# A change to a kernel

A Trainium2 kernel in raw Bass. Each change is traced through the code before it is run; then its result is given, and at the end why.

## The inputs

From the reference program:

~~~python
kernel_name = 'mk_sandwich_d2_jaxref_r8_3ded7b'
~~~

The reference program's inputs, by name, type and shape:

~~~text
L0_attn_hidden_states: float32 [4, 1024, 256]
L0_attn_ln_w: float32 [256]
L0_attn_ln_b: float32 [256]
L0_attn_in_proj_w: float32 [1288, 256]
L0_attn_dt_bias: float32 [8]
L0_attn_A_log: float32 [8]
L0_attn_Dp: float32 [8]
L0_attn_norm_w: float32 [512]
L0_attn_out_proj_w: float32 [256, 512]
L0_attn_fc1_w: float32 [1024, 256]
L0_attn_fc1_b: float32 [1024]
L0_attn_fc2_w: float32 [256, 1024]
L0_attn_fc2_b: float32 [256]
L0_ffn_gate_w: float32 [8, 256]
L0_ffn_gate_bias: float32 [8]
L0_ffn_shared_gw: float32 [704, 256]
L0_ffn_shared_dw: float32 [256, 352]
L0_ffn_up_w: float32 [8, 352, 256]
L0_ffn_down_w: float32 [8, 256, 176]
L1_attn_wq: float32 [256, 256]
L1_attn_bq: float32 [256]
L1_attn_wk: float32 [256, 256]
L1_attn_bk: float32 [256]
L1_attn_wv: float32 [256, 256]
L1_attn_bv: float32 [256]
L1_attn_wo: float32 [256, 256]
L1_attn_bo: float32 [256]
L1_ffn_router_weight: float32 [8, 256]
L1_ffn_ws: float32 [8, 1024, 256]
L1_ffn_w2s: float32 [8, 256, 512]
~~~

## The kernel

This version passes the check below. Parts that the changes do not touch are left out, as marked.

~~~python
import concourse.bass as bass
from concourse import mybir
from contextlib import ExitStack
F32 = mybir.dt.float32
F32R = mybir.dt.float32r
BF16 = mybir.dt.bfloat16
I32 = mybir.dt.int32
U32 = mybir.dt.uint32
ALU = mybir.AluOpType
ACT = mybir.ActivationFunctionType
AX = mybir.AxisListType
P = 128
BATCH, SEQ, D = 4, 1024, 256
TOKENS = BATCH * SEQ
TILES = TOKENS // P
GT = 4
GROUP = GT * P
GROUPS = TILES // GT
KD = D // P
EPS = 1e-5
# ... lines 21 to 25 left out
    def sb(self, name, shape, dt=F32):
        return self.ctx.enter_context(self.nc.sbuf_tensor(f"{self.stage}_{name}", shape, dt))
    def pb(self, name, shape, dt=F32):
        return self.ctx.enter_context(self.nc.psum_tensor(f"{self.stage}_{name}", shape, dt))
    def sem(self, name):
        self.sems.append(self.nc.alloc_semaphore(name=f"{self.stage}_{name}"))
        return self.sems[-1]
# ... lines 33 to 35 left out
def chain_of(eng, sem, at=0):
    n = [0]
    def link(ins, wait=True):
        n[0] += 1
        ins.then_inc(sem, 1)
        if wait:
            eng.wait_ge(sem, at + n[0])
    link.n = n
    return link
def wait(eng, sem, value):
    if not isinstance(value, int) or value > 0:
        eng.wait_ge(sem, value)
# ... lines 48 to 57 left out
XBD = CC - CX
FC1_TILES = INTER // P
Z_TILES = D_INNER // P
HALF = (slice(0, 64), slice(64, 128))
# ... lines 62 to 73 stand in the diff
    with ExitStack() as ctx:
        s = Scope(nc, ctx, "mb")
        sb, pb, sem = s.sb, s.pb, s.sem
        N32 = GT * HEADS
# ... lines 78 to 88 left out
        LNW = sb("LNW", [P, KD])
# ... lines 90 to 94 left out
        AH = sb("AH", [P, HEADS])
        NEGA = sb("NEGA", [P, HEADS])
        DSK = sb("DSK", [P, HEADS])
        KEEP = sb("KEEP", [P, GROUPS])
# ... lines 99 to 106 stand in the diff
        RSTD = [sb(f"RSTD{n}", [P, GT]) for n in range(3)]
        XN = sb("XN", [P, GT, D])
        XNB = sb("XNB", [P, GT, D])
        H = sb("H", [P, GT, D])
        HT = sb("HT", [P, KD, GROUP])
# ... lines 112 to 141 left out
        U = sb("U", [P, GT, D])
        UN = sb("UN", [P, GT, D])
# ... lines 144 to 150 left out
        prep = sem("prep")
# ... lines 152 to 154 left out
        vec = sem("vec")
# ... lines 156 to 190 left out
        un_ready = sem("un_ready")
        x_done = sem("x_done")
        z_fill = sem("z_fill")
# ... lines 194 to 206 left out
        assert UNITS % 2 == 0
        seat = {name: u for u, name in enumerate(plan)}
        def read(eng, i, *name):
            u = seat[name]
            wait(eng, pp_read[u % 2], i * (UNITS // 2) + u // 2 + 1)
        def take(eng, i, *name):
# ... lines 213 to 219 stand in the diff
            for dst, src in ((IDENT[:, :], ident_d), (LNW[:, :], ln_w), (LNB[:, :], ln_b),
                             (WIN[:, :, :], w_in.rearrange("(k p) n -> p k n", p=P)),
                             (DTB[:, :], dt_bias), (AH[:, :], a_log)):
                sp.dma_start(dst, src).then_inc(c_first, 16)
            sp.dma_start(X[:, 0, :, :], x_dram[0]).then_inc(x_in, 16)
# ... lines 225 to 231 stand in the diff
                             (WF2[:, :, :], w_fc2.rearrange("(k p) n -> p k n", p=P))):
                sp.dma_start(dst, src).then_inc(c_rest, 16)
            with sp.Fori(1, GROUPS) as i:
# ... lines 235 to 247 stand in the diff
            def moments(src, mv, chain, at, done):
                for c in range(GT):
                    V.bn_stats(STAT[:, c, :], src[c]).then_inc(chain, 1)
                v.wait_ge(chain, at + GT)
                V.memset(PAUSE[:, :], 0.0).then_inc(chain, 1)
                for c in range(GT):
                    V.bn_aggr(mv[:, c, :], STAT[:, c, :]).then_inc(done, 1)
            LN_CHAIN = 2 * (GT + 1)
            def norm_x(j):
                v.wait_ge(x_in, j * 16 + 16)
                moments([X[:, j, c, :] for c in range(GT)], MV[0], ln_vec, j * LN_CHAIN, stats)
            def norm_h(j):
                v.wait_ge(rstd, j * 2 + 1)
                wait(v, xnb_ready, j * 1)
                for c in range(GT):
                    V.tensor_scalar(XN[:, c, :], X[:, j, c, :], MV[0][:, c, 0:1],
                                    RSTD[0][:, c:c + 1], ALU.subtract, ALU.mult
                                    ).then_inc(xn_ready, 1)
                v.wait_ge(xn_ready, j * GT + GT)
                moments([XN[:, c, :] for c in range(GT)], MV[1], ln_vec,
                        j * LN_CHAIN + GT + 1, stats)
            def write_h(j):
                v.wait_ge(rstd, j * 2 + 2)
                for c in range(GT):
                    V.tensor_scalar(H[:, c, :], XN[:, c, :], MV[1][:, c, 0:1],
                                    RSTD[1][:, c:c + 1], ALU.subtract, ALU.mult
# ... lines 274 to 278 left out
            def norm_u(j):
                v.wait_ge(u_rstd, j + 1)
                wait(v, x_done, j * GT)
                for c in range(GT):
                    V.tensor_scalar(UN[:, c, :], U[:, c, :], MV[2][:, c, 0:1],
                                    RSTD[2][:, c:c + 1], ALU.subtract, ALU.mult
                                    ).then_inc(un_ready, 1)
            def body(i, first, last):
# ... lines 287 to 315 left out
                rows = bank[0:64, 2 * N32:2 * N32 + P]
# ... lines 317 to 345 left out
                def carry(c):
# ... lines 347 to 362 left out
                    wait(v, ssq_done, i * GT + c)
# ... lines 364 to 368 left out
                def projected(c):
# ... lines 370 to 372 left out
                    V.scalar_tensor_tensor(
                        out=U[:, c, :], in0=bank[:, 0:D], scalar=RMS[:, c:c + 1],
                        in1=U[:, c, :], op0=ALU.mult, op1=ALU.add).then_inc(done, 1)
# ... lines 376 to 383 left out
                if not last:
# ... lines 385 to 388 left out
                if not last:
# ... lines 390 to 396 left out
                assert link.n[0] == VEC, link.n[0]
            V.memset(MHALF[:, :], -0.5).then_inc(prep, 1)
            V.memset(EPSC[:, :], EPS).then_inc(prep, 1)
# ... lines 400 to 402 left out
            V.memset(EMPTY[:, :, :], 0.0).then_inc(prep, 1)
# ... lines 404 to 406 left out
            V.memset(BT[:, :, :, :], 0.0).then_inc(prep, 1)
            V.memset(SEL[64:, :, :].bitcast(F32), 0.0).then_inc(prep, 1)
            V.memset(SEL2[64:, :, :].bitcast(F32), 0.0).then_inc(prep, 1)
            v.wait_ge(act_prep, 1)
# ... lines 411 to 418 stand in the diff
            V.tensor_copy(SEL2[0:64, :, :].rearrange("p a b -> p (a b)"),
                          ZS[0:64, :, :].rearrange("p a b -> p (a b)")).then_inc(prep, 1)
            for k in range(Z_TILES):
                V.tensor_scalar(WOUT[:, k, :], WOUT[:, k, :], NORMW[:, k:k + 1], None,
                                ALU.mult).then_inc(prep, 1)
            v.wait_ge(prep, PREPARED)
            body(0, True, False)
            with v.Fori(1, GROUPS - 1) as i:
# ... lines 427 to 429 left out
            v.wait_ge(un_ready, GROUPS * GT)
        @block.gpsimd
        def _(g):
            G = nc.gpsimd
            def inverse_std(n, chain, count, done):
                G.tensor_tensor(VE[:, :], MV[n][:, :, 1], EPSC[:, :], ALU.add).then_inc(chain, 1)
                g.wait_ge(chain, count)
                G.tensor_tensor(RSTD[n][:, :], VE[:, :], MHALF[:, :], ALU.pow).then_inc(done, 1)
# ... lines 438 to 441 left out
            def add_x(j):
                x = (lambda c: X[:, j, c, :])
                for c in range(GT):
                    g.wait_ge(un_ready, j * GT + c + 1)
                    G.tensor_tensor(x(c), x(c), UN[:, c, :], ALU.add).then_inc(x_done, 1)
            def body(i, first, last):
# ... lines 448 to 469 left out
                def operands(c):
# ... lines 471 to 481 left out
                    G.tensor_tensor(CTS[c % 2][:, :, :], CT[:, :, c * P:(c + 1) * P],
                                    ECT[:, :, :], ALU.mult).then_inc(cts_done, 1)
# ... lines 484 to 515 left out
            g.wait_ge(prep, PREPARED)
            g.wait_ge(c_rest, C_REST)
# ... lines 518 to 524 left out
            g.wait_ge(x_done, GROUPS * GT)
        @block.scalar
        def _(a):
            A = nc.scalar
            a.wait_ge(c_first, C_FIRST)
            A.activation(AH[:, :], AH[:, :], ACT.Exp).then_inc(act_prep, 1)
            with a.Fori(0, GROUPS) as i:
                link = chain_of(a, scal, i * 2)
                for k in range(KD):
                    bank, done = take(a, i, "T", k)
                    A.activation(HT[:, k, :], bank[:, :], ACT.Identity, bias=LNB[:, k:k + 1],
                                 scale=LNW[:, k:k + 1]).then_inc(done, 1)
                a.wait_ge(prep, PREPARED)
# ... lines 538 to 541 left out
                for m in (1, 3):
                    bank, done = take(a, i, "C", m)
                    A.activation(CT[:, m, :], bank[:, :], ACT.Copy).then_inc(done, 1)
# ... lines 545 to 547 left out
                A.activation(DTL[:, :, :], DTE[:, :, :], ACT.Ln, bias=1.0).then_inc(dt_log, 1)
                for c in range(GT):
                    bank, done = take(a, i, "Z", c)
                    A.activation(ZS[:, c, :], bank[:, :], ACT.Silu).then_inc(done, 1)
# ... lines 552 to 556 left out
                A.activation(EXPS[:, :, :], CAT[:, :, :], ACT.Exp).then_inc(exps_ready, 1)
                def decays(c):
                    a.wait_ge(lb_ready, i * GT + c + 1)
                    wait(a, w_done, i * GT + c)
# ... lines 561 to 566 left out
                    wait(a, cts_done, i * GT + c)
                    A.activation(ECT[:, :, :].rearrange("p m t -> p (m t)"), bank[:, :], ACT.Exp
                                 ).then_inc(done, 1)
                def square_and_turn(c):
                    a.wait_ge(g1_ready, i * GT + c + 1)
                    wait(a, ssq_done, i * GT + c)
# ... lines 573 to 590 left out
        def _(pe):
            T = nc.tensor
            pe.wait_ge(c_first, C_FIRST)
            with pe.Fori(0, GROUPS) as i:
# ... lines 595 to 607 left out
                def before(c):
                    t = slice(c * P, (c + 1) * P)
                    wait(pe, decay_done, i * GT + c)
# ... lines 611 to 630 left out
                    wait(pe, w_done, i * GT + c)
                    for q in range(2):
                        for k in range(KV):
                            at = q * GROUP + k * 2 * P
# ... lines 635 to 637 left out
                def outputs(c):
                    pe.wait_ge(xend_done, i * GT + c + 1)
                    wait(pe, s_done, i * GT + c)
# ... lines 641 to 647 left out
                    wait(pe, y_used, i * GT + c)
# ... lines 649 to 685 left out
                pe.wait_ge(prep, PREPARED)
# ... lines 687 to 693 left out
                pe.wait_ge(c_rest, C_REST)
# ... lines 695 to 715 left out
def route_stage(nc, X, XN, HTA, LOG, w_router, ident_d, weight_loads, w_load, hs):
    with ExitStack() as ctx:
        s = Scope(nc, ctx, f"rt{hs}")
        sb, pb, sem = s.sb, s.pb, s.sem
# ... lines 720 to 722 left out
        STAT = sb("STAT", [P, GT, 6])
        MV = sb("MV", [P, GT, 2])
        VE = sb("VE", [P, GT])
        RSTD = sb("RSTD", [P, GT])
        EPSC = sb("EPSC", [P, GT])
        PAUSE = sb("PAUSE", [P, 1])
        H = sb("H", [P, GT, D])
        HT = sb("HT", [P, KD, GROUP])
# ... lines 731 to 733 left out
        prep = sem("prep")
        vec = sem("vec")
# ... lines 736 to 748 left out
        def _(sp):
            sp.dma_start(IDENT[:, :], ident_d).then_inc(c_load, 16)
            sp.dma_start(WR[:, :, :], w_router.rearrange("(k p) n -> p k n", p=P)
                         ).then_inc(c_load, 16)
            for dst, src in weight_loads:
                sp.dma_start(dst, src).then_inc(w_load, 16)
        @block.vector
        def _(v):
            V = nc.vector
            def moments(j):
                for c in range(GT):
                    V.bn_stats(STAT[:, c, :], X[:, j, c, :]).then_inc(vec, 1)
                v.wait_ge(vec, j * (GT + 1) + GT)
                V.memset(PAUSE[:, :], 0.0).then_inc(vec, 1)
                for c in range(GT):
                    V.bn_aggr(MV[:, c, :], STAT[:, c, :]).then_inc(stats, 1)
            def normed(j):
                v.wait_ge(rstd, j + 1)
                wait(v, xn_kept, j * 1)
                for c in range(GT):
                    V.tensor_scalar(H[:, c, :], X[:, j, c, :], MV[:, c, 0:1],
                                    RSTD[:, c:c + 1], ALU.subtract, ALU.mult
                                    ).then_inc(h_ready, 1)
            def body(i, last):
# ... lines 773 to 775 left out
                if HTA is not None:
                    wait(v, ht_kept, i * 1)
# ... lines 778 to 785 left out
            V.memset(EPSC[:, :], EPS).then_inc(prep, 1)
# ... lines 787 to 816 left out
        def _(a):
            with a.Fori(0, GROUPS) as i:
# ... lines 819 to 824 left out
                nc.scalar.activation(HT[:, 1, :], PP[1][:, :], ACT.Copy).then_inc(ht_act, 1)
# ... lines 826 to 846 left out
def dispatch_stage(nc, XN, HTA, LOG, WT, EXP_OF, SHARED, gate_bias, w_sgate, w_sdown, tri_d,
                   rev_d, tile_d, step_d, slot_d, xs, hs):
    sigmoid = hs > 0
    with ExitStack() as ctx:
        s = Scope(nc, ctx, f"dp{hs}")
        sb, pb, sem = s.sb, s.pb, s.sem
# ... lines 853 to 860 left out
        O = [sb(f"O{n}", te) for n in range(TOPK)]
# ... lines 862 to 886 left out
        vec = sem("vec")
# ... lines 888 to 902 left out
        V = nc.vector
# ... lines 904 to 908 left out
        def _(sp):
            for dst, src in ((TRI, tri_d), (REV, rev_d), (TIDX, tile_d), (STEP, step_d),
                             (GB, gate_bias)):
                sp.dma_start(dst[:, :], src).then_inc(c_load, 16)
            sp.dma_start(SLOT[:, :, :], slot_d).then_inc(c_load, 16)
# ... lines 914 to 939 left out
        def _(v):
# ... lines 941 to 1014 left out
            if hs:
                with v.Fori(0, GROUPS) as i:
                    for m in range(NS):
                        v.wait_ge(sg_ready, i * NS + m + 1)
                        V.tensor_tensor(HS[0:HSC[m], m, :], SG[m % 2][0:HSC[m], :],
                                        PY[m % 2][0:HSC[m], :], ALU.mult).then_inc(hs_ready, 1)
# ... lines 1021 to 1026 left out
        def _(pe):
# ... lines 1028 to 1032 left out
            if hs:
                pe.wait_ge(s_load, 16 * (1 + NS))
                with pe.Fori(0, GROUPS) as i:
                    for m in range(NS):
                        pe.wait_ge(hs_ready, i * NS + max(0, m - 1))
                        for bank, off in ((PY, 0), (PGT, hs)):
                            for k in range(KD):
                                at = off + m * P
# ... lines 1041 to 1055 left out
        def _(g):
            slots = XN[:, :, :, D].rearrange("p g c -> p (g c)").bitcast(I32)
            g.wait_ge(c_load, 96)
            for n in range(TOPK):
                wait(g, scattered, 16 * TILES * n)
# ... lines 1061 to 1068 left out
def expert_stage(nc, EXP_OF, WU, WD, w_load, xs, ys, ident_d, hid):
    with ExitStack() as ctx:
        s = Scope(nc, ctx, f"ex{hid}")
        sb, pb, sem = s.sb, s.pb, s.sem
# ... lines 1073 to 1078 left out
        HT = [sb(f"HT{n}", [P, HC, P]) for n in range(2)]
# ... lines 1080 to 1087 left out
        x_load = [sem(f"x_load{n}") for n in range(AHEAD)]
# ... lines 1089 to 1098 left out
        stored = [sem(f"stored{n}") for n in range(AHEAD)]
# ... lines 1100 to 1104 left out
        def _(sp):
            sp.dma_start(IDENT[:, :], ident_d).then_inc(c_load, 16)
            for n in range(AHEAD):
                sp.dma_start(XG[n][:, :], xs_rounds[0, n]).then_inc(x_load[n], 16)
            with sp.Fori(0, ROUNDS) as i:
                for n in range(AHEAD):
                    sp.wait_ge(stored[n], i * 16 + 16)
                    sp.dma_start(XG[n][:, :], xs_rounds[i + 1, n]).then_inc(x_load[n], 16)
            for n in range(AHEAD):
                sp.wait_ge(x_load[n], 16 * (ROUNDS + 1))
        @block.gpsimd
        def _(g):
# ... lines 1117 to 1128 left out
            g.wait_ge(pause, ETILES + 1)
# ... lines 1130 to 1132 left out
        def _(a):
# ... lines 1134 to 1138 left out
            with a.Fori(0, ROUNDS) as i:
                for n in range(AHEAD):
# ... lines 1141 to 1144 left out
                    nc.scalar.activation(HT[n % 2][0:HP, :, :].rearrange("p c t -> p (c t)"),
                                         PH[0:HP, 0:HC * P], ACT.Copy).then_inc(ht_read, 1)
# ... lines 1147 to 1169 left out
        def _(pe):
            def turn(t, n, loads):
                pe.wait_ge(x_load[n], loads * 16)
                wait(pe, xt_read, t)
# ... lines 1174 to 1183 left out
            def expert(t):
                at = slice(t, t + 1) if isinstance(t, int) else bass.ds(t, 1)
# ... lines 1186 to 1189 left out
            first = expert(0)
# ... lines 1191 to 1194 left out
            with pe.Fori(0, ROUNDS) as i:
                here = expert(i * AHEAD)
                for n in range(AHEAD):
# ... lines 1198 to 1210 left out
                    turn(t + 2, (n + 2) % AHEAD, i + 1 + (n + 2) // AHEAD)
                    pe.wait_ge(ht_read, t + 1)
                    pe.wait_ge(y_read, i * AHEAD + max(0, n - 1))
# ... lines 1214 to 1221 left out
    return chunks, hid // chunks
def combine_stage(nc, X, WT, SHARED, ys, out, hs):
    with ExitStack() as ctx:
        s = Scope(nc, ctx, f"cb{hs}")
# ... lines 1226 to 1237 stand in the diff
        weighted = sem("weighted")
        added = sem("added")
        summed = sem("summed")
        vec = sem("vec")
        var_ready = sem("var_ready")
# ... lines 1243 to 1251 stand in the diff
            with sp.Fori(0, PAIRS) as i:
                for m in range(2):
                    sp.wait_ge(loaded[m], i * 16 * TOPK)
                    for n in range(TOPK):
                        sp.dma_start(GY[:, i * 2 + m, n, :, :], slots[i * 2 + m, :, n, :, :]
                                     ).then_inc(loaded[m], 16)
            for m in range(2):
                sp.wait_ge(loaded[m], PAIRS * 16 * TOPK)
            if out is not None:
                with sp.Fori(0, GROUPS) as i:
                    sp.wait_ge(x_done, i + 1)
                    sp.dma_start(out[i], X[:, i, :, :]).then_inc(stored, 16)
                sp.wait_ge(stored, 16 * GROUPS)
        @block.scalar
        def _(a):
# ... lines 1267 to 1301 stand in the diff
                    v.wait_ge(added, g + 1)
                v.wait_ge(loaded[m], (i + 1) * 16 * TOPK)
                for c in range(GT):
# ... lines 1305 to 1312 stand in the diff
                v.wait_ge(summed, g * GT + GT)
                for c in range(GT):
                    link(V.bn_stats(STAT[:, c, :], U[m][:, c, :]), wait=False)
# ... lines 1316 to 1340 stand in the diff
    tag = f"moe{hs}_"
    HC, HP = hidden_cut(hid)
    with ExitStack() as ctx:
        w_load = Scope(nc, ctx, f"moe{hs}").sem("w_load")
        def keep(name, shape, dt=F32):
            return ctx.enter_context(nc.sbuf_tensor(tag + name, shape, dt))
        WT = keep("WT", [P, TOPK, TILES])
        SHARED = keep("SHARED", [P, GROUPS, GT, D]) if hs else None
        with nc.sbuf_tensor(tag + "EXP_OF", [P, XS_TILES], I32) as EXP_OF, \
# ... lines 1350 to 1355 left out
            with ExitStack() as inner:
                def hold(name, shape):
                    return inner.enter_context(nc.sbuf_tensor(tag + name, shape, F32))
                XN = hold("XN", [P, GROUPS, GT, ROW])
                HTA = hold("HTA", [P, GROUPS, KD, GROUP]) if hs else None
                LOG = hold("LOG", [P, GROUPS, GT, EXPERTS])
                route_stage(nc, X, XN, HTA, LOG, w_router, consts["ident"], loads, w_load, hs)
                dispatch_stage(nc, XN, HTA, LOG, WT, EXP_OF, SHARED, gate_bias, w_sgate,
                               w_sdown, consts["tri"], consts["rev"], consts["tidx"],
                               consts["step"], consts["slot"], xs, hs)
            expert_stage(nc, EXP_OF, WU, WD, w_load, xs, ys, consts["ident"], hid)
        combine_stage(nc, X, WT, SHARED, ys, out, hs)
AH_HEADS, AH_DIM = 16, 16
SCALE = float(D) ** -0.5
AT = SEQ // P
HALVES = SEQ // GROUP
# ... lines 1372 to 1374 left out
SHIFT_ROW = 32
MW = 64 + SHIFT_ROW + 1
def attention_stage(nc, X, wq, bq, wk, bk, wv, bv, wo, bo, ident_d, stack_d, one_row_d):
    with ExitStack() as ctx:
        s = Scope(nc, ctx, "at")
        sb, pb, sem = s.sb, s.pb, s.sem
# ... lines 1381 to 1393 left out
        STAT = sb("STAT", [P, GT, 6])
        MV = sb("MV", [P, GT, 2])
        VE = sb("VE", [P, GT])
        RSTD = sb("RSTD", [P, GT])
        EPSC = sb("EPSC", [P, GT])
        PAUSE = sb("PAUSE", [P, 1])
        H = sb("H", [P, GT, D])
        HT = sb("HT", [P, KD, GROUP])
# ... lines 1402 to 1406 left out
        KS = sb("KS", [P, AH_HEADS, SEQ], F32R)
# ... lines 1408 to 1418 left out
        U = H
        STAGE = VS[:, :, :].rearrange("p a b -> p (a b)")[:, 0:4 * GROUP]
        UN = HT[:, :, :].rearrange("p k (a d) -> p (k a) d", d=D)
        NR, NM = 4, 3
        RING = [pb(f"RING{n}", [P, GROUP]) for n in range(NR)]
        MRING = [pb(f"MRING{n}", [P, GROUP]) for n in range(NM)]
        PO = pb("PO", [P, GROUP])
        c_load = sem("c_load")
        prep = sem("prep")
        vec = sem("vec")
        gps = sem("gps")
        stats = sem("stats")
        rstd = sem("rstd")
        h_ready = sem("h_ready")
        r_full = sem("r_full")
        r_vec = sem("r_vec")
# ... lines 1435 to 1442 left out
        x_done = sem("x_done")
# ... lines 1444 to 1474 left out
        def _(sp):
# ... lines 1476 to 1481 left out
                     (STAGE, stack_d.rearrange("p a b -> p (a b)")))
            for dst, src in loads:
                sp.dma_start(dst, src).then_inc(c_load, 16)
            sp.wait_ge(c_load, 16 * len(loads))
        CLOAD = 16 * 11
        @block.gpsimd
        def _(g):
            g.wait_ge(prep, 2)
            with g.Fori(0, BATCH) as i:
                for n in range(2 * HALVES):
                    at = i * 2 * HALVES + n
                    g.wait_ge(stats, at * GT + GT)
                    nc.gpsimd.tensor_tensor(VE[:, :], MV[:, :, 1], EPSC[:, :], ALU.add
                                            ).then_inc(gps, 1)
                    g.wait_ge(gps, at + 1)
                    nc.gpsimd.tensor_tensor(RSTD[:, :], VE[:, :], MHALF[:, :], ALU.pow
# ... lines 1498 to 1500 left out
        def _(v):
            V = nc.vector
            V.memset(MHALF[:, :], -0.5).then_inc(prep, 1)
            V.memset(EPSC[:, :], EPS).then_inc(prep, 1)
            V.memset(MP[:, :, :, :].bitcast(F32), 0.0).then_inc(prep, 1)
            V.memset(PO[:, :], 0.0).then_inc(prep, 1)
            for h in range(2):
                V.memset(KS[HALF[1 - h], h::2, :].bitcast(F32), 0.0).then_inc(prep, 1)
            v.wait_ge(c_load, CLOAD)
            V.tensor_copy(STACK[:, :, :, :].rearrange("p a b c -> p (a b c)"),
                          STAGE).then_inc(prep, 1)
            V.tensor_copy(IDENTR[:, :], IDENT[:, :]).then_inc(prep, 1)
            V.tensor_scalar(BQ[:, :], BQ[:, :], SCALE, None, ALU.mult).then_inc(prep, 1)
            v.wait_ge(prep, 9)
            PER = 2 * HALVES * (GT + 1) + QUADS * HALVES + HALVES
            with v.Fori(0, BATCH) as i:
                link = chain_of(v, vec, i * PER)
                m_at = [0]
                def take(name):
                    u, who, _ = seat[name]
# ... lines 1521 to 1526 left out
                def normed(src, dst, n, done):
                    for c in range(GT):
                        link(V.bn_stats(STAT[:, c, :], src[c]), wait=False)
                    v.wait_ge(vec, i * PER + link.n[0])
                    link(V.memset(PAUSE[:, :], 0.0), wait=False)
                    for c in range(GT):
                        V.bn_aggr(MV[:, c, :], STAT[:, c, :]).then_inc(stats, 1)
                    v.wait_ge(rstd, i * 2 * HALVES + n + 1)
                    for c in range(GT):
                        ins = V.tensor_scalar(dst[:, c, :], src[c], MV[:, c, 0:1],
                                              RSTD[:, c:c + 1], ALU.subtract, ALU.mult)
                        if done is not None:
                            ins.then_inc(done, 1)
                    return ins
                for g in range(HALVES):
                    normed([X[:, i * HALVES + g, c, :] for c in range(GT)], H, g, h_ready)
# ... lines 1543 to 1575 left out
                def shifts(quad):
                    v.wait_ge(m_read, i * NMU + m_at[0])
                    for j in range(4):
                        at = SHIFT_ROW + 64 * (j % 2)
# ... lines 1580 to 1587 left out
                def normalise(quad, g):
# ... lines 1589 to 1592 left out
                    V.tensor_tensor(out.rearrange("p t (j d) -> p t j d", j=4),
                                    o[:, :, :, 0:AH_DIM],
                                    RS[:, :, :].unsqueeze(3).to_broadcast([P, GT, 4, AH_DIM]),
                                    ALU.mult).then_inc(r_vec, 1)
# ... lines 1597 to 1611 left out
                for g in range(HALVES):
                    for c in range(GT):
                        bank = take(("Y", g * GT + c))
                        V.tensor_tensor(U[:, c, :], bank[:, 0:D], BO[:, :], ALU.add
                                        ).then_inc(r_vec, 1)
                    wait_read(v, i, seat[("Y", g * GT + GT - 1)][0])
                    link(normed([U[:, c, :] for c in range(GT)], UN, HALVES + g, None))
                    x = X[:, i * HALVES + g, :, :]
                    V.tensor_tensor(x, x, UN[:, :, :], ALU.add).then_inc(x_done, 1)
# ... lines 1621 to 1623 left out
                        V.tensor_copy(RS[:, 0, 0:1], MHALF[:, 0:1]).then_inc(r_vec, 1)
                        v.wait_ge(r_vec, i * readers["v"] + seat[name][2])
                v.wait_ge(x_done, i * HALVES + HALVES)
                assert m_at[0] == NMU
                assert link.n[0] == PER, link.n[0]
        @block.scalar
        def _(a):
            a.wait_ge(prep, 9)
            with a.Fori(0, BATCH) as i:
                def take(name):
                    u, who, _ = seat[name]
                    a.wait_ge(r_full, i * NUNITS + u + 1)
                    return RING[u % NR]
                for g in range(HALVES):
                    nc.scalar.activation(HT[:, 1, :], take(("T", g, 1))[:, :], ACT.Copy
                                         ).then_inc(r_act, 1)
                    for n in range(2):
                        wait_read(a, i, seat[("F", g, n, KD - 1)][0])
                        nc.scalar.activation(HI[n][:, :, :], F[n][:, :, :], ACT.Copy
                                             ).then_inc(hi_ready, 1)
                    for n in range(2):
                        for c in range(1, PAIRED, 2):
                            bank = take(("ST", g, n, c))
                            cols = slice(g * GROUP, (g + 1) * GROUP)
                            if n:
                                for h, r in enumerate(HALF):
                                    ins = nc.scalar.activation(KS[r, 2 * c + h, cols], bank[r, :],
                                                               ACT.Identity,
                                                               bias=ONE_ROW[r, 0:1])
                            else:
                                ins = nc.scalar.activation(QS[:, c, cols], bank[:, :], ACT.Copy)
                            ins.then_inc(r_act, 1)
                for quad in range(QUADS):
                    for g in range(HALVES):
                        for kt in range(AT):
# ... lines 1659 to 1665 left out
                            if kt == 0 and (quad or g):
                                n = quad * HALVES + g
                                a.wait_ge(pv_done, i * NGROUPS + n * AT)
                                nc.scalar.activation(OS[:, :], PO[:, :], ACT.Copy
# ... lines 1670 to 1672 left out
                nc.scalar.activation(OS[:, :], PO[:, :], ACT.Copy).then_inc(o_read, 1)
                for t in range(AT):
                    nc.scalar.activation(ATTT[t % 2][:, :], take(("AT", t))[:, 0:D], ACT.Copy
                                         ).then_inc(r_act, 1)
        @block.tensor
        def _(pe):
            T = nc.tensor
            pe.wait_ge(prep, 9)
            with pe.Fori(0, BATCH) as i:
                m_at = [0]
                order = [0]
                def put(name):
                    u, _, _ = seat[name]
                    assert u == order[0], (name, u, order[0])
                    order[0] += 1
# ... lines 1688 to 1805 left out
                for name, _ in plan:
                    if name[0] == "pad":
                        T.transpose(put(name)[:, 0:P], IDENT[:, :], IDENT[:, :]
                                    ).then_inc(r_full, 1)
# ... lines 1810 to 1816 stand in the diff
                    a["d_skip"], a["norm_w"], a["w_out"], a["w_fc1"], a["b_fc1"], a["w_fc2"],
                    a["b_fc2"], a["ident"], a["tri"], a["mask"], a["sel"],
                    a["sel2"], a["keep"], a["fill"], xs)
        moe_layer(nc, X, xs[0], ys[0], a["router0"], a["gate_bias"], a["up0"], a["down0"],
# ... lines 1821 to 1823 left out
        moe_layer(nc, X, xs[1], ys[1], a["router1"], a["gate_bias"], a["up1"], a["down1"], None, None,
                  0, 512, a, out)
def _constants(np):
    t = np.arange(P)
    full = lambda v: np.ascontiguousarray(np.broadcast_to(np.asarray(v, np.float32), (P, len(v))))
    c = {
        "ident": np.eye(P, dtype=np.float32),
        "tri": (t[:, None] <= t[None, :]).astype(np.float32),
        "mask": np.tile(np.where(t[:, None] <= t[None, :], 0, -1e30).astype(np.float32), (1, GT)),
        "keep": full(np.arange(GROUPS) % (SEQ // GROUP) != 0),
        "rev": full(EXPERTS - np.arange(EXPERTS)),
        "tidx": full(np.arange(ETILES)),
# ... lines 1836 to 1842 stand in the diff
    c["sel2"] = np.tile(np.repeat(heads, P // 2, axis=2).reshape(GT * HEADS, -1), (2, 1))
    stack = np.zeros((P, 4, 4, P), np.float32)
    d = np.arange(AH_DIM)
    for cc in range(4):
        for pair in range(2):
            src, at = (2 * cc + pair) * AH_DIM + d, 64 * pair
            stack[src, 0, cc, at + d] = 1
            stack[src, 0, cc, at + SHIFT_ROW + 1 + d] = 1
            stack[src, 1, cc, at + AH_DIM + d] = 1
            stack[src, 2, cc, at + d] = 1
            stack[src, 2, cc, at + AH_DIM + d] = 1
            stack[src, 3, cc, at + SHIFT_ROW + 1 + d] = 1
    c["stack"] = stack.reshape(P, 4, GROUP)
    c["one_row"] = np.isin(t, (SHIFT_ROW, 64 + SHIFT_ROW)).astype(np.float32)[:, None]
    return c
def _layout(np, v):
    def turned(name):
        return np.swapaxes(v[name], -1, -2)
    def chunked(name):
        return v[name].reshape(-1, P).T
    def rows(name):
        return np.broadcast_to(v[name], (P, v[name].shape[-1]))
    w = turned("L0_attn_in_proj_w")
    cut = np.cumsum([D_INNER, D_XB, HEADDIM, HEADDIM, D_INNER])
    z, x, b0, b1, c, dt = np.split(w, cut, axis=1)
    wv = np.zeros((D, AH_HEADS, VW), np.float32)
# ... lines 1869 to 1892 left out
def kernel(**inputs):
# ... lines 1894 to 1899 left out
    aps = {k: nc.dram_tensor(f"in_{k}", x.shape, mybir.dt.from_np(x.dtype),
                             kind="ExternalInput").ap() for k, x in arrays.items()}
# ... lines 1902 to 1906 left out
~~~

## The check

Each version is built for the chip and then run in the instruction-level simulator with its race detector on. The run must end, and the outputs must be finite and agree with the reference within bounds. A version can fail by a data race, a semaphore race, a deadlock, NaN or inf, wrong values, a read of memory that it has not written, or a refusal by the build. The simulator fills memory that was never written with NaN and refuses most reads of bytes that still belong to an earlier tile.

## Change 1, to the kernel above

~~~diff
--- before.py
+++ after.py
@@ -62,12 +62,11 @@
 EXPERTS, TOPK = 8, 2
 SLOTS = TOPK * TOKENS
 ETILES = SLOTS // P + EXPERTS
-AHEAD = 4
-XS_TILES = ETILES + 8
+AHEAD = 8
+XS_TILES = ETILES + AHEAD
 ROW = D + 1
-FILL = 2 * P
 BIG = 3.0e38
-assert ETILES % AHEAD == 0 and ETILES + AHEAD <= XS_TILES
+assert ETILES % AHEAD == 0
 def mamba_stage(nc, X, x_dram, w_in, ln_w, ln_b, dt_bias, a_log, d_skip, norm_w, w_out,
                 w_fc1, b_fc1, w_fc2, b_fc2, ident_d, tri_d, mask_d, sel_d, sel2_d, keep_d,
                 fill_d, routed):
@@ -99,8 +98,7 @@
         MHALF = sb("MHALF", [P, GT])
         EPSC = sb("EPSC", [P, GT])
         PAUSE = sb("PAUSE", [P, 1])
-        EMPTY = sb("EMPTY", [P, FILL // P, ROW])
-        FSLOT = sb("FSLOT", [P, FILL // P], I32)
+        EMPTY = sb("EMPTY", [P, 2, D])
         STAT = sb("STAT", [P, GT, 6])
         MV = [sb(f"MV{n}", [P, GT, 2]) for n in range(3)]
         VE = sb("VE", [P, GT])
@@ -213,7 +211,7 @@
             u = seat[name]
             eng.wait_ge(pp_full, i * UNITS + u + 1)
             return PP[u % 2], pp_read[u % 2]
-        PREPARED = 19
+        PREPARED = 18
         block = ctx.enter_context(nc.Block())
         @block.sync
         def _(sp):
@@ -225,7 +223,7 @@
             for dst, src in ((DSK[:, :], d_skip), (TRI[:, :], tri_d), (MASKF[:, :], mask_d),
                              (ZS[0:64, :, :].rearrange("p a b -> p (a b)"), sel2_d),
                              (A1[0:64, :, :].rearrange("p a b -> p (a b)"), sel_d),
-                             (KEEP[:, :], keep_d), (FSLOT[:, :], fill_d),
+                             (KEEP[:, :], keep_d),
                              (NORMW[:, :], norm_w), (BF1[:, :], b_fc1), (BF2[:, :], b_fc2),
                              (WOUT[:, :, :], w_out.rearrange("(k p) n -> p k n", p=P)),
                              (WF1[:, :, :], w_fc1.rearrange("(k p) n -> p k n", p=P)),
@@ -235,13 +233,14 @@
                 sp.wait_ge(x_in, i * 16)
                 sp.dma_start(X[:, i, :, :], x_dram[i]).then_inc(x_in, 16)
             sp.wait_ge(prep, PREPARED)
-            blocks = XS_TILES * P // FILL
+            blocks = XS_TILES // 2
             for xs in routed:
-                rows = xs.rearrange("(i p r) d -> i p r d", p=P, r=FILL // P)
+                rows = xs.rearrange("(i p r) d -> i p r d", p=P, r=2)
                 with sp.Fori(0, blocks) as i:
-                    sp.dma_start(rows[i], EMPTY[:, :, :]).then_inc(z_fill, 16)
-            sp.wait_ge(z_fill, 16 * blocks * len(routed))
-        C_FIRST, C_REST = 16 * 6, 16 * 13
+                    sp.dma_start(rows[i, :, :, 0:D], EMPTY[:, :, :]).then_inc(z_fill, 16)
+                sp.dma_start(xs[:, D:ROW].bitcast(I32), fill_d).then_inc(z_fill, 16)
+            sp.wait_ge(z_fill, 16 * (blocks + 1) * len(routed))
+        C_FIRST, C_REST = 16 * 6, 16 * 12
         @block.vector
         def _(v):
             V = nc.vector
@@ -411,8 +410,6 @@
             V.tensor_scalar(NEGA[:, :], AH[:, :], -1.0, None, ALU.mult).then_inc(prep, 1)
             v.wait_ge(c_rest, C_REST)
             V.tensor_copy(MASKB[:, :], MASKF[:, :]).then_inc(prep, 1)
-            v.wait_ge(prep, 5)
-            V.tensor_copy(EMPTY[:, :, D].bitcast(I32), FSLOT[:, :]).then_inc(prep, 1)
             V.tensor_copy(IDENTB[:, :], IDENT[:, :]).then_inc(prep, 1)
             V.tensor_copy(SEL[0:64, :, :].rearrange("p a b -> p (a b)"),
                           A1[0:64, :, :].rearrange("p a b -> p (a b)")).then_inc(prep, 1)
@@ -1226,12 +1223,12 @@
         sb, sem = s.sb, s.sem
         GY = sb("GY", [P, GROUPS, TOPK, GT, D])
         STAT = sb("STAT", [P, GT, 6])
-        MV = sb("MV", [P, GT, 2])
-        VE = sb("VE", [P, GT])
+        MV = [sb(f"MV{n}", [P, GT, 2]) for n in range(2)]
+        VE = [sb(f"VE{n}", [P, GT]) for n in range(2)]
         RSTD = sb("RSTD", [P, GT])
-        STD = sb("STD", [P, GT])
+        STD = [sb(f"STD{n}", [P, GT]) for n in range(2)]
         PAUSE = sb("PAUSE", [P, 1])
-        A = sb("A", [P, GT, D])
+        A = [sb(f"A{n}", [P, GT, D]) for n in range(2)]
         U = [sb(f"U{n}", [P, GT, D]) for n in range(2)]
         UN = sb("UN", [P, GT, D])
         loaded = [sem(f"loaded{n}") for n in range(2)]
@@ -1243,9 +1240,12 @@
         sqrt_done = sem("sqrt_done")
         un_ready = sem("un_ready")
         x_done = sem("x_done")
+        inverted = sem("inverted")
         stored = sem("stored")
         block = ctx.enter_context(nc.Block())
         PAIRS = GROUPS // 2
+        def at(t):
+            return slice(t, t + 1) if isinstance(t, int) else bass.ds(t, 1)
         slots = ys[0:SLOTS, :].rearrange("(n g c p) d -> g p n c d", n=TOPK, g=GROUPS, c=GT)
         @block.sync
         def _(sp):
@@ -1267,35 +1267,51 @@
             def weigh(i, m):
                 g = i * 2 + m
                 a.wait_ge(loaded[m], (i + 1) * 16 * TOPK)
-                a.wait_ge(summed, g * GT)
+                wait(a, summed, (i - 1) * 2 * GT + (m + 1) * GT)
                 for c in range(GT):
-                    nc.scalar.activation(A[:, c, :], GY[:, g, 0, c, :], ACT.Copy,
-                                         scale=WT[:, 0, bass.ds(g * GT + c, 1)]
-                                         ).then_inc(weighted, 1)
-            with a.Fori(0, PAIRS) as i:
-                for m in range(2):
-                    weigh(i, m)
-                    g = i * 2 + m
-                    a.wait_ge(var_ready, g + 1)
-                    nc.scalar.activation(STD[:, :], VE[:, :], ACT.Sqrt).then_inc(sqrt_done, 1)
+                    nc.scalar.activation(A[m][:, c, :], GY[:, g, 0, c, :], ACT.Copy,
+                                         scale=WT[:, 0, at(g * GT + c)]).then_inc(weighted, 1)
+            def root(i, m):
+                a.wait_ge(var_ready, i * 2 + m + 1)
+                nc.scalar.activation(STD[m][:, :], VE[m][:, :], ACT.Sqrt).then_inc(sqrt_done, 1)
+            def pair(i, last):
+                weigh(i, 1)
+                root(i, 0)
+                if not last:
+                    weigh(i + 1, 0)
+                root(i, 1)
+            weigh(0, 0)
+            pair(0, False)
+            with a.Fori(1, PAIRS - 1) as i:
+                pair(i, False)
+            pair(PAIRS - 1, True)
         @block.gpsimd
         def _(g_):
             G = nc.gpsimd
+            def add_shared(i, m):
+                if hs:
+                    g = i * 2 + m
+                    g_.wait_ge(weighted, g * GT + GT)
+                    G.tensor_tensor(A[m][:, :, :], A[m][:, :, :], SHARED[:, g, :, :], ALU.add
+                                    ).then_inc(added, 1)
             def add_x(g):
                 g_.wait_ge(un_ready, g * GT + GT)
                 G.tensor_tensor(X[:, g, :, :], X[:, g, :, :], UN[:, :, :], ALU.add
                                 ).then_inc(x_done, 1)
-            with g_.Fori(0, GROUPS) as i:
-                if hs:
-                    g_.wait_ge(weighted, i * GT + GT)
-                    G.tensor_tensor(A[:, :, :], A[:, :, :], SHARED[:, i, :, :], ALU.add
-                                    ).then_inc(added, 1)
-                add_x(i)
+            add_shared(0, 0)
+            with g_.Fori(0, PAIRS - 1) as i:
+                add_shared(i, 1)
+                add_x(i * 2)
+                add_shared(i + 1, 0)
+                add_x(i * 2 + 1)
+            add_shared(PAIRS - 1, 1)
+            add_x(GROUPS - 2)
+            add_x(GROUPS - 1)
             g_.wait_ge(x_done, GROUPS)
         @block.vector
         def _(v):
             V = nc.vector
-            PER = GT + 3
+            PER = GT + 2
             def gather(i, m):
                 g = i * 2 + m
                 if hs:
@@ -1305,8 +1321,8 @@
                     v.wait_ge(weighted, g * GT + c + 1)
                     V.scalar_tensor_tensor(
                         out=U[m][:, c, :], in0=GY[:, g, 1, c, :],
-                        scalar=WT[:, 1, bass.ds(g * GT + c, 1)],
-                        in1=A[:, c, :], op0=ALU.mult, op1=ALU.add).then_inc(summed, 1)
+                        scalar=WT[:, 1, at(g * GT + c)],
+                        in1=A[m][:, c, :], op0=ALU.mult, op1=ALU.add).then_inc(summed, 1)
             def moments(i, m):
                 g = i * 2 + m
                 link = chain_of(v, vec, g * PER)
@@ -1316,25 +1332,32 @@
                 v.wait_ge(vec, g * PER + GT)
                 link(V.memset(PAUSE[:, :], 0.0), wait=False)
                 for c in range(GT):
-                    ins = V.bn_aggr(MV[:, c, :], STAT[:, c, :])
+                    ins = V.bn_aggr(MV[m][:, c, :], STAT[:, c, :])
                 link(ins)
-                V.tensor_scalar(VE[:, :], MV[:, :, 1], EPS, None, ALU.add
+                V.tensor_scalar(VE[m][:, :], MV[m][:, :, 1], EPS, None, ALU.add
                                 ).then_inc(var_ready, 1)
             def normed(i, m):
                 g = i * 2 + m
                 v.wait_ge(sqrt_done, g + 1)
-                V.reciprocal(RSTD[:, :], STD[:, :]).then_inc(vec, 1)
-                v.wait_ge(vec, g * PER + PER)
-                v.wait_ge(x_done, g)
+                V.reciprocal(RSTD[:, :], STD[m][:, :]).then_inc(inverted, 1)
+                v.wait_ge(inverted, g + 1)
+                wait(v, x_done, g)
                 for c in range(GT):
-                    V.tensor_scalar(UN[:, c, :], U[m][:, c, :], MV[:, c, 0:1],
+                    V.tensor_scalar(UN[:, c, :], U[m][:, c, :], MV[m][:, c, 0:1],
                                     RSTD[:, c:c + 1], ALU.subtract, ALU.mult
                                     ).then_inc(un_ready, 1)
-            with v.Fori(0, PAIRS) as i:
-                for m in range(2):
-                    gather(i, m)
-                    moments(i, m)
-                    normed(i, m)
+            def pair(i, first):
+                gather(i, 0)
+                moments(i, 0)
+                if not first:
+                    normed(i - 1, 1)
+                gather(i, 1)
+                moments(i, 1)
+                normed(i, 0)
+            pair(0, True)
+            with v.Fori(1, PAIRS) as i:
+                pair(i, False)
+            normed(PAIRS - 1, 1)
             v.wait_ge(un_ready, GROUPS * GT)
 def moe_layer(nc, X, xs, ys, w_router, gate_bias, w_up, w_down, w_sgate, w_sdown, hs, hid,
               consts, out):
@@ -1810,7 +1833,7 @@
 def whole_program(nc, a, out):
     xs = [nc.dram_tensor(f"routed_rows{n}", (XS_TILES * P, ROW), F32, kind="Internal").ap()
           for n in range(2)]
-    ys = [nc.dram_tensor(f"expert_rows{n}", (SLOTS + FILL, D), F32, kind="Internal").ap()
+    ys = [nc.dram_tensor(f"expert_rows{n}", (SLOTS + XS_TILES * P, D), F32, kind="Internal").ap()
           for n in range(2)]
     with nc.sbuf_tensor("X", [P, GROUPS, GT, D], F32) as X:
         mamba_stage(nc, X, a["x"], a["w_in"], a["ln_w"], a["ln_b"], a["dt_bias"], a["a_log"],
@@ -1836,7 +1859,7 @@
         "step": full(P * np.arange(TILES)),
         "slot": (np.arange(TOPK)[None, :, None] * TOKENS + np.arange(TILES)[None, None, :] * P
                  + t[:, None, None]).astype(np.int32),
-        "fill": (SLOTS + np.arange(FILL)).astype(np.int32).reshape(P, FILL // P),
+        "fill": (SLOTS + np.arange(XS_TILES * P)).astype(np.int32)[:, None],
     }
     heads = np.eye(GT * HEADS, dtype=np.float32)[:, :, None]
     c["sel"] = np.tile(np.repeat(heads, P, axis=2).reshape(GT * HEADS, -1), (2, 1))
~~~

### Trace

1. The hunks in order.
   - Constants: `AHEAD` 4 to 8, `XS_TILES = ETILES + AHEAD`, `FILL` removed.
   - `EMPTY` becomes [P, 2, D] and `FSLOT` goes.
   - `PREPARED` 19 to 18.
   - The `c_rest` list loses `FSLOT`, and `C_REST` becomes 16*12.
   - The fill DMAs write columns 0:D, plus one DRAM-to-DRAM DMA per `xs` for column D; the `z_fill` total changes.
   - The vector loses `wait_ge(prep, 5)` and the copy into `EMPTY`.
   - Combine: `MV`, `VE`, `STD`, `A` become pairs. There is a new semaphore `inverted` and a helper `at`. ACT, Pool and Vector are software-pipelined, and `PER` becomes GT+2.
   - `ys` grows to SLOTS + XS_TILES*P rows. The `fill` constant becomes (XS_TILES*P, 1).

2. Constants. TOKENS = 4096, SLOTS = 8192, ETILES = 64 + 8 = 72, and 72 % 8 = 0. XS_TILES = 80, as before. `EXP_OF` and the row count of `xs` therefore keep their shapes.

3. Fill. `blocks` = 80 // 2 = 40, and 40*128*2 = 10240 rows, which is all of `xs`. `EMPTY` [P,2,256] matches `rows[i, :, :, 0:D]`. The column DMA has `xs[:, D:ROW].bitcast(I32)` at [10240,1] against `fill_d` at [10240,1], both 4 bytes.
   - Do the two kinds overlap? Columns 0:256 and column 256 are disjoint.
   - Is the descriptor limit met? The Trainium skill's DMA page caps an HWDGE engine at 65,535 descriptors. 10240 one-element runs over 16 engines are 640 each.
   - `z_fill` ends at 16*(40+1)*2 = 1312, the value waited for. Nothing reads `xs` before the block ends. Closed.

4. Row numbers. `fill` runs from 8192 to 18431, and `ys` has 8192 + 10240 = 18432 rows, so every filler slot is in range and unique. Combine reads `ys[0:SLOTS, :]` only. The scatter's own bounds argument, if any, is left out.

5. Prep counts. The old list had 13 `c_rest` loads; without `FSLOT` there are 12. One `prep` increment was removed, so 19 becomes 18. The removed `wait_ge(prep, 5)` guarded the `EMPTY` memset against the removed copy. The next printed copies, into `MASKB`, `IDENTB` and `SEL[0:64]`, read loads covered by `c_rest` or `c_first`, and `SEL[64:]` is a disjoint memset. SP still waits for the `EMPTY` memset through `prep`. Closed.

6. Expert stage with AHEAD 8. SP loads round 0, then `xs_rounds[i + 1, n]`. If ROUNDS = 72/8 = 9, the last round index is 9 and ten rounds of 8 make 80 tiles, all filled.
   - PE at i=0, n=6 calls `turn(t + 2, 0, 2)`, needing `x_load[0]` at 32. SP issues that load after `stored[0]` reaches 16, which tile 0 gives earlier.
   - At i=8, n=7: `turn(_, 1, 10)` needs 160, and there are 1 + 9 loads of tile 1. Exact.
   - `HT[n % 2]` keeps its parity because 8 is even.
   - `XG` grows by 4*1028 = 4112 bytes, if each is one row of 257 floats. The remaining tiles and the space total are left out. `y_read` and `ht_read` count tiles, not rounds.

7. Combine, ACT. GROUPS = 8, PAIRS = 4. `weigh(0,0)` waits on -4 and `weigh(0,1)` on 0, both ints, so both are skipped. `weigh(1,0)` waits `summed` >= 4, meaning `gather(0,0)` has read `A[0]`. `weigh(3,1)` waits 2*8+8 = 24, the end of group 5, the last user of `A[1]`. The loop runs i = 1, 2, and its `weigh(i + 1, 0)` reaches group 6; the tail does `weigh(3,1)`, `root(3,0)`, `root(3,1)`. Each group is weighed once and rooted once, in order.

8. Combine, deadlock question. Vector: gather(0,0), moments, gather(0,1), moments, normed(0,0); then per i: gather(i,0), moments, normed(i-1,1), gather(i,1), moments, normed(i,0); finally normed(3,1). Pool: add_shared(0,0); per i in 0..2: shared(i,1), add_x(2i), shared(i+1,0), add_x(2i+1); tail shared(3,1), add_x(6), add_x(7).
   - Trip 0: Pool's shared(0,1) needs `weighted` 8, given by `weigh(0,1)` without a wait on `summed`. normed(0,0) needs `sqrt_done` 1, from `root(0,0)`. add_x(0) needs `un_ready` 4.
   - Trip 1: gather(1,0) needs `added` 3. That follows add_x(0) and `weigh(1,0)`, both free. normed(0,1) needs `sqrt_done` 2 and `x_done` 1. gather(1,1) needs `added` 4, after add_x(1), which needs `un_ready` 8 from normed(0,1), already issued. normed(1,0) needs `x_done` 2.
   - Last: normed(3,1) needs `sqrt_done` 8 and `x_done` 7; add_x(6) needs `un_ready` 28 from normed(3,0). No cycle.

9. Counters. `moments` adds 4 + 1 + 1 = 6 = GT+2 to `vec`. Group 5 starts at 30, waits 34 and then 36. The reciprocal now counts on `inverted`, waited at g+1, so interleaving no longer mixes with `vec`. All increments of each come from one queue in order. `loaded[m]` keeps at most one pair outstanding, so its waits at 32*(i+1) are full counts.

10. Cross-engine reuse. `VE[m]` is rewritten in moments(i,m), after normed(i-1,m) waited for that root. `STD[m]` is rewritten by root(i,m) after `var_ready`, whose instruction comes on Vector after the reciprocal that read `STD[m]`. `UN` is rewritten after `x_done` >= g. `A[m]` on Pool sits between `weighted` and `added`. All are ordered.

11. Same-engine reuse. normed(i-1,0) reads `U[0]` and is directly followed by gather(i,0), which writes `U[0]`. Is that a race? With `hs`, `added` >= 2i+1 follows Pool's add_x(2i-2), which waited for those reads. With hs = 0, no semaphore stands between them. The same holds for `U[1]`, and for `RSTD` between normed(3,0) and normed(3,1).
   - These are write-after-read on one queue. The Trainium skill's Vector page calls the engine strict FIFO, and says a next op does not start until the pipe has emptied, except that one not held can start earlier. Its measured hazard is a read after a write, not this. A later instruction's write cannot precede an earlier one's streaming read by that account, though a strict detector could still object. The residual doubt stays here.

12. Operands. `at` gives `slice(t, t+1)` for the peeled ints, so `WT` stays [P,1]. Pool's operands are all SBUF. Combine adds one `A` of 4096 bytes and a few small tiles beside a 64 KiB `GY`, which is small.

13. Weighing. Fill, counts and pipelining close. The riskiest new access is gather's write of `U[m]` right after normed's read of it in the hs = 0 layer. It rests on the Vector queue's order rather than on a semaphore, so a data race report is the chief alternative. Left-out expert lines carry a little more risk. A pass is forecast.

Verdict before the run: it passes the check (chance of passing: 69 in 100).

### Result

The version was refused by the build.

~~~text
ValueError: Your last dimension for routed_rows0 ap.ap=[[257, 10240]] isn't contiguous! This results in O(n) DMAs for 1 element each. Fix or silence with `dma_start(..., allow_slow_non_contiguous=True)` or `with nc.allow_non_contiguous_dma(reason=...)`, which add [1, 1] padding
  line 1926, in kernel: whole_program(nc, aps, out)
  line 1839, in whole_program: mamba_stage(nc, X, a["x"], a["w_in"], a["ln_w"], a["ln_b"], a["dt_bias"], a["a_log"],
  line 216, in mamba_stage: @block.sync
  line 241, in _: sp.dma_start(xs[:, D:ROW].bitcast(I32), fill_d).then_inc(z_fill, 16)
~~~

## Trying a fix

The message names `routed_rows0`, the first `xs`, with pattern `[[257, 10240]]`: 10240 rows of `XS_TILES * P`, one element each, `ROW` = 257 elements apart. That is `xs[:, D:ROW].bitcast(I32)`, the destination of the DMA that the change added for the filler slots. Its last dimension names single elements in steps of a row, so the builder refuses it before any run. The descriptor count in step 3 did not cover this rule. The second `xs` has the same layout and would be refused too. A repair has to write slot and zeros together as whole contiguous rows, and each row still needs its own slot. One `EMPTY` tile cannot hold 10240 slots, so the `fill` constant carries whole rows, copied tile by tile. `EMPTY` and its memset stay, unused, so that no `prep` count moves.

~~~diff
--- before.py
+++ after.py
@@ -234,11 +234,10 @@
                 sp.dma_start(X[:, i, :, :], x_dram[i]).then_inc(x_in, 16)
             sp.wait_ge(prep, PREPARED)
-            blocks = XS_TILES // 2
+            filler = fill_d.rearrange("(i p) d -> i p d", p=P)
             for xs in routed:
-                rows = xs.rearrange("(i p r) d -> i p r d", p=P, r=2)
-                with sp.Fori(0, blocks) as i:
-                    sp.dma_start(rows[i, :, :, 0:D], EMPTY[:, :, :]).then_inc(z_fill, 16)
-                sp.dma_start(xs[:, D:ROW].bitcast(I32), fill_d).then_inc(z_fill, 16)
-            sp.wait_ge(z_fill, 16 * (blocks + 1) * len(routed))
+                rows = xs.bitcast(I32).rearrange("(i p) d -> i p d", p=P)
+                with sp.Fori(0, XS_TILES) as i:
+                    sp.dma_start(rows[i], filler[i]).then_inc(z_fill, 16)
+            sp.wait_ge(z_fill, 16 * XS_TILES * len(routed))
         C_FIRST, C_REST = 16 * 6, 16 * 12
         @block.vector
@@ -1860,5 +1859,6 @@
         "slot": (np.arange(TOPK)[None, :, None] * TOKENS + np.arange(TILES)[None, None, :] * P
                  + t[:, None, None]).astype(np.int32),
-        "fill": (SLOTS + np.arange(XS_TILES * P)).astype(np.int32)[:, None],
+        "fill": np.pad((SLOTS + np.arange(XS_TILES * P)).astype(np.int32)[:, None],
+                       ((0, 0), (D, 0))),
     }
     heads = np.eye(GT * HEADS, dtype=np.float32)[:, :, None]
~~~

Both sides of each copy are now [128, 257] int32 with a contiguous last dimension, and 80 copies per tensor cover all 10240 rows. `z_fill` ends at 16 * 80 * 2 = 2560, the value waited for. No on-chip space is added. The new risk is the 10.5 MB constant and DRAM-to-DRAM copies indexed on both sides. Behind the refusal may stand the `AHEAD` = 8 space and semaphore totals, or the combine stage's unguarded reuse of `U[m]`. Chance of passing: 62 in 100.

The patched version failed with a data race.

~~~text
RaceCondition: Single-core race (core 0)
WRITE(cb352_RSTD) without proper synchronization with prior op READ(cb352_RSTD) which is DVE instruction #1320, but this WRITE is only synchronized with DVE instructions through #1319.
Prior Instruction I-4216 : DVE TensorScalarPtr wait:S[cb352_x_done]>=R[DVE_tmp_4006] out=[dt.float32@cb352_UN_set:[[1024, 128], [1, 256]]] in=[dt.float32@cb352_U0_set:[[1024, 128], [1, 256]], dt.float32@cb352_MV0_set:[[8, 128], [1, 1]], dt.float32@cb352_RSTD_set:[[4, 128], [1, 1]]] op0=AluOpType.subtract reverse0=False op1=AluOpType.mult reverse1=False apply_transpose=False is_tensor_scalar_addr=False is_scalar_tensor_tensor=False is_tensor_tensor_scan=False negate_second_output=False  update:S[cb352_un_ready]++1
[cut]
~~~

### A second try, on top of the first

The first fault is gone: the version builds and runs, and a race it hid now shows, the one step 11 left in doubt. `cb352` is the combine stage with `hs` = 352. READ #1320 is `normed(3,0)`'s `UN` instruction using `RSTD`; the WRITE is the reciprocal of tail call `normed(3,1)`. The last Vector wait before it, on `inverted`, covers only reciprocal #1319, and `sqrt_done` 8 leads back to `moments(3,1)`, which is earlier still. The added line `normed(PAIRS - 1, 1)` puts the two calls together. The same slip stands in the layer with `hs` = 0, where `gather` rewrites `U[m]` straight after `normed` read it, without `added` between them. A wait on `un_ready` at the end of `normed` orders both. The cut message names nothing further.

~~~diff
--- before.py
+++ after.py
@@ -1346,4 +1346,5 @@
                                     RSTD[:, c:c + 1], ALU.subtract, ALU.mult
                                     ).then_inc(un_ready, 1)
+                v.wait_ge(un_ready, g * GT + GT)
             def pair(i, first):
                 gather(i, 0)
~~~

After group g the Vector engine has issued exactly `g * GT + GT` increments of `un_ready`, all its own, so the wait cannot deadlock and every read of `RSTD`, `U[m]` and `MV[m]` is complete before the next write. `STAT` and `VE[m]` already have waits, and `UN` has `x_done`. No space or other count changes. What remains is a fault in a stage behind this one, chiefly the second MoE layer, whose lines are partly left out. Chance of passing: 87 in 100.

The patched version passed the check.

The run confirms both repairs together; the patched version was not run on a chip. The patch cures the fault. The wait ends every `normed`, though with `hs` = 352 `added` already orders the rewrites of `U[m]`, and only the tail needs it there. The runs do not show whether a chip would meet this race. Zeros no longer come from `EMPTY`, whose tile and memset could go if `PREPARED` drops by one. The first try's "A repair has to write slot and zeros together as whole contiguous rows" is too strong: the message itself offers `allow_slow_non_contiguous=True` and `nc.allow_non_contiguous_dma`. "The last Vector wait before it, on `inverted`" is wrong: `x_done` and `sqrt_done` waits follow, covering no later Vector read.

## Why change 1 failed

In raw Bass, unless the kernel explicitly allows it, the builder refuses a DMA whose last dimension is not contiguous once the unit column has dropped; that rule comes from the message, and the Trainium skill's DMA page gives the reason, one descriptor per element. Before the change, whole rows left `EMPTY`.

Behind it stood a second rule: the check wants a Vector write ordered by a wait or an explicit drain after a Vector read of the same bytes. The single call order `gather`, `moments`, `normed` used to supply it for `RSTD`.

On a chip. The build refuses this version, so no program exists and nothing reaches a chip.

The trace in hindsight. Step 3 went wrong. It counted "10240 one-element runs over 16 engines are 640 each" and closed on the 65,535 limit. It had found the strided one-word runs and assumed that only the descriptor count mattered, though the printed shape `(XS_TILES * P, ROW)` gives their step and the DMA page warns against a strided last dim.

Step 11 named the right pair, `RSTD` between `normed(3,0)` and `normed(3,1)`, and found that no semaphore stood between them. It then let queue order answer for the check, and step 13 forecast a pass, naming a data race only as the chief alternative. Step 13 was also wrong to say that fill and pipelining close, and it placed the riskiest access only in the `hs` = 0 layer, while the tail reuse of `RSTD` stands in both layers and was reported with `hs` = 352. The first try's run reported that race on `RSTD`. The reuse of `U[m]` with `hs` = 0 was never reported by itself: the patched version orders it with the same wait.

Step 11 also left out that `moments` rewrites `MV[m]`, which is safe because waits on `summed` and `vec` come first. It credited the Vector page with the words strict FIFO, which stand on the TensorE and PSUM pages instead.

To carry over. When a change gives a DMA a new slice, such as one column of a wider DRAM tensor, work out the step of the last dimension that remains after a unit dimension drops. In raw Bass, if it is not contiguous, the build refuses it unless the kernel allows it explicitly; a descriptor count under the limit does not settle it. When a change reorders calls on one engine, look at the peeled tail too, and find what orders each read before the next write of the same bytes.
